# A change to a kernel

A Trainium2 kernel in Tile. Each change is traced through the code before it is run; then its result is given, and at the end why.

## The inputs

The reference program's inputs, by name, type and shape:

~~~text
x: float32 [32, 128, 128]
ctx_1024: float32 [32, 128, 128]
mask_1x1xSxS2_if1: int32 [1, 1, 128, 128]
L0_attn_w_qkv: float32 [384, 128]
L0_attn_w_out: float32 [128, 128]
L0_xattn_Wq: float32 [128, 128]
L0_xattn_bq: float32 [128]
L0_xattn_Wk: float32 [128, 128]
L0_xattn_bk: float32 [128]
L0_xattn_Wv: float32 [128, 128]
L0_xattn_bv: float32 [128]
L0_xattn_Wo: float32 [128, 128]
L0_xattn_bo: float32 [128]
L0_ffn_Wq: float32 [128, 128]
L0_ffn_Wk: float32 [128, 128]
L0_ffn_Wv: float32 [128, 128]
L0_ffn_Wo: float32 [128, 128]
L0_ffn_Wff: float32 [128, 128]
L1_attn_w_qkv: float32 [128, 384]
L1_xattn_Wq: float32 [128, 128]
L1_xattn_bq: float32 [128]
L1_xattn_Wk: float32 [128, 128]
L1_xattn_bk: float32 [128]
L1_xattn_Wv: float32 [128, 128]
L1_xattn_bv: float32 [128]
L1_xattn_Wo: float32 [128, 128]
L1_xattn_bo: float32 [128]
L1_ffn_W_up: float32 [64, 1024]
L1_ffn_A_up: float32 [64, 64, 32]
L1_ffn_B_up: float32 [64, 64, 32]
L1_ffn_scale_up: float32 [1]
L1_ffn_bias_up: float32 [4096]
L1_ffn_W_down: float32 [64, 4096]
L1_ffn_A_down: float32 [64, 32, 64]
L1_ffn_B_down: float32 [64, 32, 64]
L1_ffn_scale_down: float32 [1]
L1_ffn_bias_down: float32 [1024]
L2_attn_w_in: float32 [384, 128]
L2_attn_b_in: float32 [384]
L2_attn_conv_w: float32 [384, 3]
L2_attn_conv_b: float32 [384]
L2_attn_w1: float32 [64, 33]
L2_attn_b1: float32 [64]
L2_attn_w2: float32 [256, 64]
L2_attn_b2: float32 [256]
L2_attn_filt_bias: float32 [2, 128]
L2_attn_filt_decay: float32 [2, 128]
L2_attn_w_out: float32 [128, 128]
L2_attn_b_out: float32 [128]
L2_xattn_W_q: float32 [128, 128]
L2_xattn_b_q: float32 [128]
L2_xattn_W_k: float32 [128, 128]
L2_xattn_b_k: float32 [128]
L2_xattn_W_v: float32 [128, 128]
L2_xattn_b_v: float32 [128]
L2_xattn_W_out: float32 [128, 128]
L2_xattn_b_out: float32 [128]
L2_ffn_W1: float32 [512, 128]
L2_ffn_b1: float32 [512]
L2_ffn_W2: float32 [128, 512]
L2_ffn_b2: float32 [128]
L2_ffn_scale: float32 []
L3_attn_Wq: float32 [128, 1024]
L3_attn_Wk: float32 [128, 1024]
L3_attn_Wv: float32 [128, 1024]
L3_attn_W_pre_th: float32 [16, 16]
L3_attn_W_post_th: float32 [16, 16]
L3_attn_mem_k: float32 [16, 4, 64]
L3_attn_mem_v: float32 [16, 4, 64]
L3_attn_head_scale_params: float32 [1, 16, 1, 1]
L3_attn_Wg: float32 [128, 1024]
L3_attn_bg: float32 [1024]
L3_attn_Wo: float32 [1024, 128]
L3_xattn_wq: float32 [128, 128]
L3_xattn_bq: float32 [128]
L3_xattn_wk: float32 [128, 128]
L3_xattn_bk: float32 [128]
L3_xattn_wv: float32 [128, 128]
L3_xattn_bv: float32 [128]
L3_ffn_Wqkv: float32 [6, 128, 3072]
L3_ffn_q_scale: float32 [6, 64]
L3_ffn_k_scale: float32 [6, 64]
L3_ffn_Wo: float32 [6, 1024, 128]
L3_ffn_ln_g: float32 [6, 128]
L3_ffn_ln_b: float32 [6, 128]
L3_ffn_W1: float32 [6, 128, 682]
L3_ffn_b1: float32 [6, 682]
L3_ffn_W2: float32 [6, 341, 128]
L3_ffn_b2: float32 [6, 128]
~~~

## The kernel

This version passes the check below. Parts that the changes do not touch are left out, as marked.

~~~python
import math
from contextlib import ExitStack
import ml_dtypes
import numpy as np
import concourse.bacc as bacc
import concourse.bass as bass
import concourse.tile as tile
from concourse import mybir
from concourse.bass_utils import run_bass_kernel_spmd
from concourse.masks import make_identity
F32 = mybir.dt.float32
BF16 = mybir.dt.bfloat16
# ... lines 13 to 16 left out
AX = mybir.AxisListType
PSUM = bass.MemoryType.PSUM
DRAM = bass.MemoryType.DRAM
NB = 32
S = 128
# ... lines 22 to 53 left out
def _cols(i):
# ... lines 55 to 62 left out
    for j in range(3):
        rows = slice(j * 128, (j + 1) * 128)
# ... lines 65 to 92 left out
def _constants():
    p = np.arange(128)
    f = np.float32
    bf = ml_dtypes.bfloat16
# ... lines 97 to 101 left out
    small = [
        (p[:, None] % 32 // 8 == np.arange(4)),
        (p[:, None] // 32 == np.arange(4)),
        (p[:, None] // 64 == np.arange(2)),
        (p[:, None] % 32),
        (p[:, None] % 64),
        (p[:, None] // 4 == np.arange(32)),
        (p[:, None] // 2 == np.arange(64)),
        (p[:, None] % 8 == np.arange(8)),
        (p[:, None] == 2 * np.arange(8) + 1),
        (p[:, None] == np.arange(4)),
    ]
    c["small"] = np.concatenate([a.astype(f) for a in small], axis=1)
    c["big"] = np.stack([
        (p[:, None] + p[None, :] == 127),
        (p[:, None] + 1 == p[None, :]),
        (p[None, :] // 8 % 4 == p[:, None] // 32),
        (p[:, None] % 4 == p[None, :] // 32),
        (p[:, None] % 2 == p[None, :] // 64),
    ], axis=1).astype(f)
    q, k = p[:, None], p[None, :]
    causal = np.where(k > q, f(-125.0), f(0.0))
    band = np.where((k > q) | (q > k + 32), f(-1.0e30), f(0.0))
# ... lines 125 to 130 stand in the diff
    fr = t[:, None] * inv[None, :]
    fr = np.concatenate([fr, fr], -1)
    base = ((half + f(0.4 * 64)) / f(1.4 * 64)).astype(f)
    power = (t - 64) / f(16)
    sc = np.power(base[None, :], power[:, None]).astype(f)
    sc = np.concatenate([sc, sc], -1)
    sgn = np.where(np.arange(64) < 32, f(-1), f(1))
    cos, sin = np.cos(fr).astype(f), (np.sin(fr) * sgn).astype(f)
    c["rot"] = np.stack([np.stack([cos * sc, sin * sc], 1), np.stack([cos / sc, sin / sc], 1)], 1).astype(f)
    return {"c_" + n: np.ascontiguousarray(v) for n, v in c.items()}
SMALL = {}
_at = 0
for _n, _w in (("m4", 4), ("r4", 4), ("h2", 2), ("j32", 1), ("j64", 1), ("g32", 32), ("t64", 64), ("a8", 8),
# ... lines 144 to 146 left out
BIG = {n: j for j, n in enumerate(("anti", "shift", "bd", "lup", "ldn"))}
def _layout(i):
    mats, cols, rows = _mats(i), _cols(i), _rows(i)
    a = {
        "x": i["x"], "ctx": i["ctx_1024"],
        "mask": np.asarray(i["mask_1x1xSxS2_if1"]).reshape(128, 128),
        "mats": np.stack(list(mats.values()), axis=1),
        "cols": np.stack(list(cols.values()), axis=1),
        "rows": np.stack(list(rows.values()))[None],
    }
    wu = np.asarray(i["L1_ffn_W_up"]).reshape(64, 8, 128).transpose(2, 1, 0)
    a["wup"] = wu
    wd = np.asarray(i["L1_ffn_W_down"]).reshape(64, 64, 64).transpose(1, 2, 0)
    a["wdn"] = np.concatenate([wd, wd], axis=0)
    bu = np.asarray(i["L1_ffn_bias_up"]).reshape(64, 64)
    a["bup"] = np.concatenate([bu, bu], axis=0)
    a["bdn"] = np.tile(np.asarray(i["L1_ffn_bias_down"]).reshape(8, 128), (16, 1))
    au = np.asarray(i["L1_ffn_A_up"]).reshape(64, 64, 8, 4).transpose(0, 3, 2, 1).reshape(64, 32, 64)
    bu = np.asarray(i["L1_ffn_B_up"]).transpose(0, 2, 1)
    a["tup"] = np.concatenate([au, bu], axis=2).reshape(64 * 32, 128)
    ad = np.asarray(i["L1_ffn_A_down"]).reshape(64, 8, 4, 64).transpose(0, 3, 2, 1).reshape(64, 64, 32)
    bd = np.asarray(i["L1_ffn_B_down"]).transpose(0, 2, 1)
    a["tdn"] = np.concatenate([ad, bd], axis=2).reshape(64 * 64, 64)
    a["fw1"] = np.asarray(i["L2_attn_w1"]).T
    a["fw2"] = np.asarray(i["L2_attn_w2"]).T
    b2 = np.asarray(i["L2_ffn_b2"])
    z = np.zeros((128, 4), b2.dtype)
    z[:, 0] = b2
    a["lb"] = np.stack([np.asarray(i["L2_ffn_b1"]), z.reshape(512)])
    a["aw"] = np.concatenate([np.asarray(i[f"L3_attn_W{n}"]) for n in "qkvg"], axis=1)
    a["awo"] = np.asarray(i["L3_attn_Wo"]).reshape(8, 128, 128).transpose(1, 0, 2)
    a["abg"] = np.asarray(i["L3_attn_bg"]).reshape(1, 1024)
    pre = np.repeat(np.asarray(i["L3_attn_W_pre_th"]).T, 8, axis=0)
# ... lines 180 to 185 stand in the diff
    a["dwo"] = np.asarray(i["L3_ffn_Wo"]).reshape(DEPTH, 8, 128, 128).transpose(0, 2, 1, 3)
    w1 = np.asarray(i["L3_ffn_W1"])
    a["dw1"] = w1
    w2 = np.asarray(i["L3_ffn_W2"])
    w2 = np.concatenate([w2, np.asarray(i["L3_ffn_b2"])[:, None], np.zeros((DEPTH, 384 - 342, 128), w2.dtype)], axis=1)
    a["dw2"] = w2.reshape(DEPTH, 3, 128, 128).transpose(0, 2, 1, 3)
    qs = np.stack([np.asarray(i["L3_ffn_q_scale"]), np.asarray(i["L3_ffn_k_scale"])], axis=1)
    a["dqs"] = np.stack([qs, np.concatenate([qs[..., 32:], qs[..., :32]], -1)], axis=2).reshape(1, DEPTH * 256)
    a.update(_constants())
    return {n: np.ascontiguousarray(v) for n, v in a.items()}, list(mats), list(cols), list(rows)
class General:
    def __init__(self, ctx, tc, i, out, names):
        self.tc, self.nc, self.i, self.out = tc, tc.nc, i, out
        nc = self.nc
        mats, cols, rows = names
        self.mat_at = {n: j for j, n in enumerate(mats)}
        self.col_at = {n: j for j, n in enumerate(cols)}
        self.row_at = {n: j for j, n in enumerate(rows)}
        cp = self.cp = ctx.enter_context(tc.tile_pool(name="const", bufs=1))
        self.X = cp.tile([128, NB, 128], F32, name="X")
# ... lines 206 to 214 left out
        self.rows = load("rows")
        self.big = load("c_big")
        self.ident = cp.tile([128, 128], F32, name="ident")
        make_identity(nc, self.ident)
        self.identh = cp.tile([128, 2, 128], BF16, name="identh")
        nc.vector.tensor_copy(self.identh[:, 0, :], self.ident)
        nc.vector.tensor_scalar(self.identh[:, 1, :], self.ident, 80.0, None, ALU.mult)
# ... lines 222 to 225 left out
        self.mv = cp.tile([128, NB, 2], F32, name="mv")
        self.rstd = cp.tile([128, NB], F32, name="rstd")
    def load_x(self):
        for g in range(4):
            self.nc.sync.dma_start(out=self.X[:, 8 * g:8 * g + 8, :],
                                   in_=self.i["x"][8 * g:8 * g + 8].rearrange("b s d -> s b d"))
    def pools(self, es, pre=""):
        self.sp = es.enter_context(self.tc.tile_pool(name=pre + "small", bufs=4))
        self.ps2 = es.enter_context(self.tc.tile_pool(name=pre + "ps2", bufs=2, space=PSUM))
        self.ps1 = es.enter_context(self.tc.tile_pool(name=pre + "ps1", bufs=4, space=PSUM))
    general = True
    def run(self):
# ... lines 238 to 246 stand in the diff
        if self.general:
            self.l3_ffn()
    def all(self, pre=""):
        with ExitStack() as es:
# ... lines 251 to 257 stand in the diff
    def row(self, n):
        return self.rows[0:1, self.row_at[n], :]
    def sm(self, n):
        a, b = SMALL[n]
        return self.small[:, a:b]
    def bg(self, n):
        return self.big[:, BIG[n], :]
    def p1(self, shape, name="p1"):
        return self.ps1.tile(shape, F32, tag="p1", name=name)
    def p2(self, shape, name="p2"):
        return self.ps2.tile(shape, F32, tag="p2", name=name)
    def mm(self, out, lhsT, rhs, start=True, stop=True):
        self.nc.tensor.matmul(out, lhsT=lhsT, rhs=rhs, start=start, stop=stop)
    def stats(self, src, b):
        st = self.sp.tile([128, 6], F32, tag="bnst", name="bnst")
        self.nc.vector.bn_stats(st, src)
        self.nc.vector.bn_aggr(self.mv[:, b, :], st)
    def rstds(self, lo=0, hi=NB):
        r = self.rstd[:, lo:hi]
        self.nc.scalar.activation(r, self.mv[:, lo:hi, 1], AF.Sqrt, bias=self.eps)
        self.nc.vector.reciprocal(r, r)
    def norm4(self, wk, src, b4, name="xn"):
        xn = wk.tile([128, 4, 128], F32, tag=name, name=name)
        for j in range(4):
            b = 4 * b4 + j
            self.nc.vector.tensor_scalar(xn[:, j, :], src[:, b, :], self.mv[:, b, 0:1],
                                         self.rstd[:, b:b + 1], ALU.subtract, ALU.mult)
        return xn
    def trans4(self, wk, t, name="xnT"):
        p = self.p1([128, 512])
        for j in range(4):
            self.nc.tensor.transpose(p[:, 128 * j:128 * j + 128], t[:, j, :], self.ident)
        o = wk.tile([128, 512], F32, tag=name, name=name)
        self.nc.vector.tensor_copy(o, p)
        return o
    def addx(self, b, y):
        self.nc.vector.tensor_tensor(self.X[:, b, :], self.X[:, b, :], y, ALU.add)
        self.stats(self.X[:, b, :], b)
    def context(self, cx):
        nc = self.nc
        self.ctxT = cx.tile([128, NB * 128], F32, name="ctxT")
        with self.tc.tile_pool(name="ctxin", bufs=2) as wk:
            for g in range(8):
                t = wk.tile([128, 4, 128], F32, tag="ct", name="ct")
                nc.sync.dma_start(out=t, in_=self.i["ctx"][4 * g:4 * g + 4].rearrange("b s d -> s b d"))
                p = self.p1([128, 512])
                for j in range(4):
                    nc.tensor.transpose(p[:, 128 * j:128 * j + 128], t[:, j, :], self.ident)
                nc.scalar.copy(self.ctxT[:, 512 * g:512 * g + 512], p)
    def mha(self, pre, cross, scale, causal=False, mask=None, out=True):
        nc, tc = self.nc, self.tc
        ob = f"{pre}_bo" in self.row_at
        with ExitStack() as es:
            wk = es.enter_context(tc.tile_pool(name=pre, bufs=2))
            one = es.enter_context(tc.tile_pool(name=pre + "1", bufs=1))
# ... lines 313 to 323 left out
            for b4 in range(NB // 4):
# ... lines 325 to 328 left out
                qT = wk.tile([128, 512], F32, tag="qT", name="qT")
# ... lines 330 to 346 left out
                vp = self.p1([128, 512])
# ... lines 348 to 412 left out
    def l0_ffn(self):
        nc, tc = self.nc, self.tc
        scale = 128.0 ** -0.5
        with ExitStack() as es:
            wk = es.enter_context(tc.tile_pool(name="L0f", bufs=2))
            one = es.enter_context(tc.tile_pool(name="L0f1", bufs=1))
            Z = one.tile([128, NB, 128], F32, name="Z")
            ss = one.tile([128, NB], F32, name="ss")
            self.rstds()
            for b4 in range(NB // 4):
# ... lines 423 to 425 left out
                kT = wk.tile([128, 512], F32, tag="kT", name="kT")
# ... lines 427 to 434 left out
                vp = self.p1([128, 512])
# ... lines 436 to 490 left out
        q = wk.tile([128, 128], F32, tag="sq", name="sq")
        self.nc.scalar.activation(q, y, AF.Square, accum_out=out)
    def l2scale(self, ss):
        nc = self.nc
        nc.scalar.activation(ss, ss, AF.Sqrt)
        nc.vector.tensor_scalar(ss, ss, 1e-12, None, ALU.max)
        nc.vector.reciprocal(ss, ss)
# ... lines 498 to 517 left out
        R = wk.tile([128, 2, G, 2], F32, tag="R" + kind, name="R")
# ... lines 519 to 531 left out
    def l1_ffn(self):
        nc, tc, i = self.nc, self.tc, self.i
        with ExitStack() as es:
            wk = es.enter_context(tc.tile_pool(name="L1f", bufs=2))
            one = es.enter_context(tc.tile_pool(name="L1f1", bufs=1))
# ... lines 537 to 645 left out
    def l2_attn(self):
        nc, tc, i = self.nc, self.tc, self.i
        with ExitStack() as es:
            wk = es.enter_context(tc.tile_pool(name="L2a", bufs=2))
            one = es.enter_context(tc.tile_pool(name="L2a1", bufs=1))
            dr = es.enter_context(tc.tile_pool(name="L2ad", bufs=1, space=DRAM))
            flt = dr.tile([2, 128, 256], F32, name="flt")
            with tc.tile_pool(name="L2af", bufs=1) as fp:
# ... lines 654 to 722 left out
            tz = es.enter_context(tc.tile_pool(name="L2at", bufs=3))
            for n, (src, gate, dst) in enumerate(((V, X0, X0), (X0, X1, X1))):
                for c in range(8):
                    T = tz.tile([128, 16, 128], F32, tag="T", name="T")
# ... lines 727 to 742 left out
    def l2_ffn(self):
        nc, tc, i = self.nc, self.tc, self.i
        sc4 = self.col("scale_lora")[0:4]
        with ExitStack() as es:
            wk = es.enter_context(tc.tile_pool(name="L2f", bufs=2))
            one = es.enter_context(tc.tile_pool(name="L2f1", bufs=1))
# ... lines 749 to 796 left out
    def l3_xattn(self):
        nc, tc = self.nc, self.tc
        scale = 128.0 ** -0.5
        with ExitStack() as es:
            wk = es.enter_context(tc.tile_pool(name="L3x", bufs=2))
            self.rstds()
            for b4 in range(NB // 4):
                xnT = self.trans4(wk, self.norm4(wk, self.X, b4))
                kvT = self.ctxT[:, 512 * b4:512 * b4 + 512]
                qp = self.p1([128, 512])
                self.mm(qp, self.mat("L3x_q"), xnT)
                qT = wk.tile([128, 512], F32, tag="qT", name="qT")
                nc.scalar.activation(qT, qp, AF.Identity, bias=self.col("L3x_bq"))
                kp = self.p1([128, 512])
                self.mm(kp, self.mat("L3x_k"), kvT)
                kT = wk.tile([128, 512], F32, tag="kT", name="kT")
                nc.vector.tensor_scalar(kT, kp, self.col("L3x_bk"), None, ALU.add)
                vp = self.p1([128, 4, 128])
                sp = self.p1([128, 4, 128], "sp")
                for j in range(4):
                    c = slice(128 * j, 128 * j + 128)
                    self.mm(vp[:, j, :], kvT[:, c], self.mat("L3x_v"), stop=False)
                    self.mm(vp[:, j, :], self.ones, self.row("L3x_bv"), start=False)
                    self.mm(sp[:, j, :], qT[:, c], kT[:, c])
                v = wk.tile([128, 4, 128], F32, tag="v", name="v")
                nc.scalar.copy(v, vp)
                mx = wk.tile([128, 4], F32, tag="mx", name="mx")
                nc.vector.tensor_reduce(mx, sp, AX.X, ALU.max)
                t = wk.tile([128, 4, 128], F32, tag="t", name="t")
                nc.vector.tensor_tensor(t, sp, mx.unsqueeze(2).to_broadcast([128, 4, 128]), ALU.subtract)
                nc.scalar.activation(t, t, AF.Exp, scale=scale)
                rs = wk.tile([128, 4], F32, tag="rs", name="rs")
                nc.vector.tensor_reduce(rs, t, AX.X, ALU.add)
                nc.vector.reciprocal(rs, rs)
                PT = self.trans4(wk, t, "PT")
                for j in range(4):
                    b = 4 * b4 + j
                    y = self.p1([128, 128], "y")
                    self.mm(y, PT[:, 128 * j:128 * j + 128], v[:, j, :])
                    nc.vector.scalar_tensor_tensor(self.X[:, b, :], y, rs[:, j:j + 1], self.X[:, b, :],
                                                   ALU.mult, ALU.add)
                    self.stats(self.X[:, b, :], b)
    def l3_attn(self):
        nc, tc, i = self.nc, self.tc, self.i
        J = 132
        with ExitStack() as es:
            wk = es.enter_context(tc.tile_pool(name="L3a", bufs=1))
            w2 = es.enter_context(tc.tile_pool(name="L3a2", bufs=2))
            one = es.enter_context(tc.tile_pool(name="L3a1", bufs=1))
            dr = es.enter_context(tc.tile_pool(name="L3ad", bufs=2, space=DRAM))
            aw = one.tile([128, 4, 1024], F32, name="aw")
            nc.sync.dma_start(out=aw, in_=i["aw"].rearrange("d (w e) -> d w e", w=4))
            awo = one.tile([128, 8, 128], F32, name="awo")
# ... lines 850 to 852 left out
            hide = one.tile([128, 16 * J], F32, name="hide")
            nc.sync.dma_start(out=hide, in_=i["c_mem"])
            ath = one.tile([128, 48], F32, name="ath")
# ... lines 856 to 859 left out
            mix1 = one.tile([128, 16, 8], F32, name="mix1")
# ... lines 861 to 863 left out
            mix2 = one.tile([128, 16, 8], F32, name="mix2")
# ... lines 865 to 867 left out
            mk = w2.tile([4, 16, 64], F32, tag="raw", name="mk")
            nc.sync.dma_start(out=mk, in_=i["amk"].rearrange("m (h d) -> m h d", h=16))
            sq = wk.tile([4, 16, 64], F32, tag="sq", name="msq")
            nc.vector.tensor_tensor(sq, mk, mk, ALU.mult)
            ss = w2.tile([4, 16], F32, tag="ss", name="mss")
# ... lines 873 to 886 left out
                    ss = w2.tile([128, 2, 32], F32, tag="ss", name="ss")
                    for e in range(2):
                        x = xnT[:, 256 * pair + 128 * e:256 * pair + 128 * e + 128]
                        raw = w2.tile([128, 32, 64], F32, tag="raw", name="raw")
# ... lines 891 to 894 left out
                            sq = wk.tile([128, 16, 64], F32, tag="sq", name="sq")
# ... lines 896 to 904 left out
    def l3_attn_one(self, b, wk, w2, dr, raw, rn, x, aw, awo, abg, hide, mv, mix1, mix2, kT):
        nc = self.nc
        J = 132
        nc.gpsimd.tensor_tensor(raw, raw, rn.unsqueeze(2).to_broadcast([128, 32, 64]), ALU.mult)
        flat = raw.rearrange("p h d -> p (h d)")
        qT = wk.tile([128, 8, 128], F32, tag="qT", name="qT")
        for w, dst in ((0, qT), (1, kT[:, :, 4:J])):
# ... lines 912 to 917 left out
        dots = wk.tile([128, 8, 2, J], F32, tag="dots", name="dots")
        for c0, n in ((0, 3), (3, 3), (6, 2)):
# ... lines 920 to 926 left out
        scr = dr.tile([128, 16, J], F32, tag="scr", name="scr")
        nc.sync.dma_start(out=scr.rearrange("i g j -> i (g j)"), in_=dots.rearrange("p c e j -> p (c e j)"))
        rows = wk.tile([128, 16, J], F32, tag="rows", name="rows")
# ... lines 930 to 932 left out
        e2 = wk.tile([128, 16, J], F32, tag="e2", name="e2")
        ef = e2.rearrange("p b j -> p (b j)")
        for c0 in (0, 1024, 2048):
# ... lines 936 to 942 left out
        top = w2.tile([128, 9, 8], F32, tag="top", name="top")
        thr = w2.tile([128, 9, 8], F32, tag="thr", name="thr")
        mx = w2.tile([128, 16], F32, tag="mx", name="mx")
        nc.vector.tensor_reduce(mx[:, 0:B0], e2[:, 0:B0, 0:8 * B0 + 4], AX.X, ALU.max)
        for ib in range(B0, 16):
# ... lines 948 to 950 left out
            work = w2.tile([128, J], F32, tag="work", name="work")
            for r in range(7):
                nc.vector.match_replace(out=work[:, 0:n], in_to_replace=m8, in_values=cur, imm_value=-3.4e38)
                cur, m8 = work[:, 0:n], thr[:, ib - B0, :]
                nc.vector.max(m8, cur)
        nc.vector.tensor_copy(mx[:, B0:16], top[:, :, 0])
        ex = wk.tile([128, 16, J], F32, tag="ex", name="ex")
        nc.vector.tensor_tensor(ex, e2, mx.unsqueeze(2).to_broadcast([128, 16, J]), ALU.subtract)
        nc.scalar.activation(ex, ex, AF.Exp)
        kept = e2[:, B0:16, :]
# ... lines 961 to 966 left out
        aT = wk.tile([128, 16, 16, 8], F32, tag="aT", name="aT")
        aM = wk.tile([4, 16, 16, 8], F32, tag="aM", name="aM")
# ... lines 969 to 975 left out
        th = wk.tile([128, 1024], F32, tag="th", name="th")
        vp = self.p2([128, 1024], "vp")
# ... lines 978 to 981 left out
        gp = self.p2([128, 1024], "gp")
# ... lines 983 to 986 left out
        nc.scalar.activation(th, gp, AF.Tanh, scale=0.5)
# ... lines 988 to 1010 left out
    def l3_ffn(self):
        nc, tc, i = self.nc, self.tc, self.i
        with ExitStack() as es:
            one = es.enter_context(tc.tile_pool(name="L3f1", bufs=1))
# ... lines 1015 to 1029 left out
            for l in range(DEPTH):
# ... lines 1031 to 1042 left out
                with tc.tile_pool(name=f"L3fa{l}", bufs=2) as wk:
                    self.band_layer(wk, Z, zs2, va2, wqkv, wo, tab)
                with tc.tile_pool(name=f"L3ff{l}", bufs=2) as wk:
                    self.gated_layer(wk, Z, l, w1, w2)
    def band_layer(self, wk, Z, zs2, va2, wqkv, wo, tab):
        nc = self.nc
        for b4 in range(NB // 4):
# ... lines 1050 to 1055 left out
            for pair in range(2):
                ss = wk.tile([128, 2, 32], F32, tag="ss", name="ss")
                raws = []
                for e in range(2):
                    x = zs[:, 2 * pair + e, :]
                    raw = wk.tile([128, 32, 64], F32, tag="raw", name="raw")
                    for w in range(2):
                        pp = self.p2([128, 16, 64], "qk")
# ... lines 1064 to 1066 left out
                        sq = wk.tile([128, 16, 64], F32, tag="sq", name="sq", bufs=1)
# ... lines 1068 to 1083 left out
    def band_one(self, b, wk, Z, x, raw, rn, va, wqkv, wo):
        nc = self.nc
        nc.gpsimd.tensor_tensor(raw, raw, rn.unsqueeze(2).to_broadcast([128, 32, 64]), ALU.mult)
        flat = raw.rearrange("p h d -> p (h d)")
# ... lines 1088 to 1094 left out
        vp = self.p2([128, 16, 64], "vp")
# ... lines 1096 to 1128 left out
    def gated_layer(self, wk, Z, l, w1, w2):
# ... lines 1130 to 1142 left out
        for b4 in range(NB // 4):
# ... lines 1144 to 1155 left out
            for c in range(3):
                m = min(128, 341 - 128 * c)
                gp = self.p1([128, 512], "gp")
# ... lines 1159 to 1168 left out
            for j in range(4):
                for c, (u, m) in enumerate(us):
# ... lines 1171 to 1173 left out
            nc.vector.tensor_tensor(z, z, y, ALU.add)
            if l == DEPTH - 1:
                x = self.X[:, 4 * b4:4 * b4 + 4, :]
                nc.gpsimd.tensor_tensor(x, x, z, ALU.add)
class Fast(General):
    LOW, HIGH = 1.0e-20, 1.0e25
    general = False
    def __init__(self, *a):
        super().__init__(*a)
        nc, cp = self.nc, self.cp
        self.cert = cp.tile([128, 2, 16], F32, name="cert")
        nc.vector.memset(self.cert, 1.0)
        self.bandT = cp.tile([128, 4, 128], BF16, name="bandT")
        nc.gpsimd.memset(self.bandT, 0.0)
        for sign, base in ((1, 0), (-1, 32)):
            nc.gpsimd.affine_select(out=self.bandT, in_=self.bandT, pattern=[[0, 4], [sign, 128]],
                                    compare_op=ALU.is_ge, fill=-1.0e30, base=base, channel_multiplier=-sign)
        self.bandT = self.bandT.rearrange("p c q -> p (c q)")
        self.ncert = 0
# ... lines 1193 to 1199 stand in the diff
    def look(self, recip):
        for f, op in enumerate((ALU.min, ALU.max)):
            self.nc.vector.tensor_reduce(self.cert[:, f, self.ncert:self.ncert + 1], recip, AX.XY, op)
        self.ncert += 1
    def verdict(self):
        nc = self.nc
        ext = self.cp.tile([128, 2], F32, name="ext")
        nc.vector.tensor_reduce(ext[:, 0:1], self.cert[:, 0, :], AX.X, ALU.min)
        nc.vector.tensor_reduce(ext[:, 1:2], self.cert[:, 1, :], AX.X, ALU.max)
        nc.vector.tensor_scalar(ext[:, 0:1], ext[:, 0:1], 1.0 / self.HIGH, None, ALU.is_ge)
        nc.vector.tensor_scalar(ext[:, 1:2], ext[:, 1:2], 1.0 / self.LOW, None, ALU.is_le)
        good = self.cp.tile([128, 1], F32, name="good")
# ... lines 1212 to 1215 left out
        with self.tc.tile_pool(name="psv", bufs=1, space=PSUM) as ps:
# ... lines 1217 to 1220 left out
    def mha(self, pre, cross, scale, causal=False, mask=None, out=True):
        if self.general:
            return super().mha(pre, cross, scale, causal, mask, out)
        nc, tc = self.nc, self.tc
        ob = f"{pre}_bo" in self.row_at
        with ExitStack() as es:
            wk = es.enter_context(tc.tile_pool(name=pre, bufs=2))
            one = es.enter_context(tc.tile_pool(name=pre + "1", bufs=1))
# ... lines 1229 to 1236 left out
            if mask is not None:
# ... lines 1238 to 1242 left out
                mp = self.p1([128, 128], "mp")
# ... lines 1244 to 1251 left out
            if cross:
# ... lines 1253 to 1255 left out
                tp = self.p1([128, 1], "bv")
# ... lines 1257 to 1264 left out
            for b4 in range(NB // 4):
# ... lines 1266 to 1284 left out
                kT = wk.tile([128, 512], F32, tag="kT", name="kT")
# ... lines 1286 to 1289 left out
                vp = self.p1([128, 512])
# ... lines 1291 to 1298 left out
                for j2 in range(2):
# ... lines 1300 to 1323 left out
                    tp = self.p1([128, 2, 2, 2, 2, 4, 8], "tp")
# ... lines 1325 to 1348 left out
    def rsqrt(self, wk, v, name):
        nc, n = self.nc, v.shape[-1]
        y = wk.tile([128, n], F32, tag="ry" + name, name="ry")
        t = wk.tile([128, n], F32, tag="rt" + name, name="rt")
        yi = y.bitcast(I32)
        nc.vector.tensor_scalar(yi, v.bitcast(I32), 1, None, ALU.logical_shift_right)
        nc.vector.tensor_scalar(yi, yi, -1.0, 1597463007.0, ALU.mult, ALU.add)
        for _ in range(3):
            nc.vector.tensor_tensor(t, y, y, ALU.mult)
            nc.vector.scalar_tensor_tensor(t, t, -0.5, v, ALU.mult, ALU.mult)
            nc.vector.scalar_tensor_tensor(y, t, 1.5, y, ALU.add, ALU.mult)
        return y
    def l3_ffn(self):
# ... lines 1362 to 1364 left out
        N, G = DEPTH * NB, DEPTH * NB // 4
        with ExitStack() as es:
            one = es.enter_context(tc.tile_pool(name="L3f1", bufs=1))
            wt = es.enter_context(tc.tile_pool(name="L3fw", bufs=2))
            wk = es.enter_context(tc.tile_pool(name="L3f", bufs=2))
            p2 = es.enter_context(tc.tile_pool(name="L3fp2", bufs=3, space=PSUM))
# ... lines 1371 to 1373 left out
            def banks(shape, name):
                return p2.tile(shape, F32, tag="b", name=name)
# ... lines 1376 to 1390 left out
            W, S, F = {}, {}, {}
# ... lines 1392 to 1415 left out
            def queries(n):
                wqkv, tab = W[n // NB][0], W[n // NB][4]
                x = zs2[n // 4 % 2][:, n % 4, :]
                raw = wk.tile([128, 32, 64], F32, tag="raw", name="raw", bufs=3)
                ss = wk.tile([128, 32], F32, tag="ss", name="ss")
                for w in range(2):
                    pp = banks([128, 16, 64], "qk")
                    for u in range(2):
                        c = 1024 * w + 512 * u
                        self.mm(pp[:, 8 * u:8 * u + 8, :], x, wqkv[:, c:c + 512])
                    sq = wk.tile([128, 16, 64], F32, tag="sq", name="sq", bufs=1)
                    nc.scalar.activation(sq, pp, AF.Square)
                    r = raw[:, 16 * w:16 * w + 16, :]
                    t = wk.tile([128, 16, 2, 32], F32, tag="rt", name="rt", bufs=1)
                    swap = bass.AP(pp.tensor, pp.offset + 32, [list(pp.ap[0]), [64, 16], [-32, 2], [1, 32]])
                    nc.vector.tensor_tensor(t, swap, tab[:, w, 1, :].rearrange("p (o d) -> p o d", o=2).unsqueeze(1)
                                            .to_broadcast([128, 16, 2, 32]), ALU.mult)
                    nc.vector.tensor_tensor(r, pp, tab[:, w, 0, :].unsqueeze(1).to_broadcast([128, 16, 64]), ALU.mult)
                    nc.gpsimd.tensor_tensor(r, r, t.rearrange("p h o d -> p h (o d)"), ALU.add)
                    nc.vector.tensor_reduce(ss[:, 16 * w:16 * w + 16], sq, AX.X, ALU.add)
                S[n] = {"raw": raw, "ss": ss}
            def scaled(n):
                s = S[n]
                v = wk.tile([128, 32], F32, tag="ssv", name="ssv")
                nc.vector.tensor_scalar(v, s["ss"], 1e-24, None, ALU.max)
                rn = self.rsqrt(wk, v, "s")
                nc.gpsimd.tensor_tensor(s["raw"], s["raw"], rn.unsqueeze(2).to_broadcast([128, 32, 64]), ALU.mult)
            def turned(n):
                s = S[n]
                wqkv = W[n // NB][0]
                flat = s["raw"].rearrange("p h d -> p (h d)")
# ... lines 1447 to 1453 left out
                vp = banks([128, 16, 64], "vp")
# ... lines 1455 to 1459 left out
            def scores(n):
# ... lines 1461 to 1463 left out
                for f in range(2):
# ... lines 1465 to 1473 left out
                    nc.scalar.activation(P.rearrange("p h q -> p (h q)"), sc.rearrange("p e c q -> p (e c q)"), AF.Exp,
                                         scale=8.0)
# ... lines 1476 to 1509 left out
            def ff_norm(g):
# ... lines 1511 to 1516 left out
                mv = wk.tile([128, 4, 2], F32, tag="fmv", name="fmv")
# ... lines 1518 to 1537 left out
            def ff_up(g):
# ... lines 1539 to 1541 left out
                for c in range(3):
                    m = min(128, 341 - 128 * c)
                    gp = bank([128, 512], "gp")
# ... lines 1545 to 1556 left out
            def ff_down(g):
                l = g // 8
                w2, us = W[l][3], F.pop(g)["u"]
                y = bank([128, 4, 128], "fy")
                for j in range(4):
                    for c, u in enumerate(us):
                        m = (128, 128, 86)[c]
                        self.mm(y[:, j, :], u[0:m, 128 * j:128 * j + 128], w2[0:m, c, :], start=c == 0, stop=c == 2)
                b = slice(4 * (g % 8), 4 * (g % 8) + 4)
                z = Z[:, b, :]
                nc.vector.tensor_tensor(z, z, y, ALU.add)
                if l == DEPTH - 1:
                    x = self.X[:, b, :]
                    nc.gpsimd.tensor_tensor(x, x, z, ALU.add)
            weights(0)
            shifted(0)
            for t in range(N + 12):
                for fn, lag in ((projected, 5), (values, 4), (scores, 3), (turned, 2), (scaled, 1), (queries, 0)):
                    n = t - lag
                    if 0 <= n < N:
                        if fn is queries and n % NB == NB - 4 and n // NB + 1 < DEPTH:
                            weights(n // NB + 1)
                        fn(n)
                for fn, lag in ((ff_down, 6 + 3), (ff_up, 6 + 2), (ff_turn, 6 + 1), (ff_norm, 6)):
                    n = t - lag
                    if n >= 0 and n % 4 == 3 and n < N:
# ... lines 1583 to 1588 stand in the diff
    nc = tc.nc
    k = Fast(ctx, tc, i, out, names)
    k.all()
    bad = k.verdict()
    with tc.If(nc.values_load(bad, min_val=0, max_val=1) > 0):
        k.general = True
        k.load_x()
        General.all(k, "g")
    for g in range(4):
        nc.sync.dma_start(out=out[8 * g:8 * g + 8].rearrange("b s d -> s b d"), in_=k.X[:, 8 * g:8 * g + 8, :])
def kernel(**inputs):
    nc = bacc.Bacc("TRN2", target_bir_lowering=False, num_devices=1)
    arrays, *names = _layout({n: np.asarray(v) for n, v in inputs.items()})
    aps = {n: nc.dram_tensor(f"in_{n}", a.shape, mybir.dt.from_np(a.dtype), kind="ExternalInput").ap()
           for n, a in arrays.items()}
    out = nc.dram_tensor("out_x", (NB, S, D), F32, kind="ExternalOutput").ap()
    with tile.TileContext(nc) as tc, ExitStack() as ctx:
# ... lines 1606 to 1608 left out
~~~

## The check

Each version is built for the chip and then run in the instruction-level simulator with its race detector on. The run must end, and the outputs must be finite and agree with the reference within bounds. A version can fail by a data race, a semaphore race, a deadlock, NaN or inf, wrong values, a read of memory that it has not written, or a refusal by the build. The simulator fills memory that was never written with NaN and refuses most reads of bytes that still belong to an earlier tile. Tile gives a tile its slot at its first write; tiles of one tag take their slots in the order in which the code first writes them, while other ready work may be reordered; a deadlock over slots is found when the kernel is built.

## Change 1, to the kernel above

~~~diff
--- before.py
+++ after.py
@@ -125,6 +125,15 @@
     c["half"] = np.concatenate([np.tile(causal, (1, 4)), np.tile(band, (1, 4))], axis=1).astype(bf)
     a, ib, j = (p % 8)[:, None, None], np.arange(16)[None, :, None], np.arange(132)[None, None, :]
     c["mem"] = np.where(8 * ib + a < j - 4, f(FMASK), f(0.0)).reshape(128, 16 * 132)
+    hide = np.full((128, 1360), -1.0e30, f)
+    for ib in range(16):
+        w = 32 * (ib // 4) + 36
+        at = (0, 144, 416, 832)[ib // 4] + (ib % 4) * w
+        hide[:, at:at + w] = np.where((8 * ib + p % 8)[:, None] < np.arange(w)[None] - 4, f(-1.0e30), f(0.0))
+    c["hide"] = hide.astype(bf)
+    c["hide2"] = 2 * c["hide"][:, 348:1096].astype(f)
+    c["pick"] = np.where(p[:, None] % 8 + 5 == np.arange(16), f(-1), f(0))
+    c["own"] = (p[:, None] // 8 == np.arange(16)).astype(f)
     half = np.arange(0, 64, 2, dtype=f)
     inv = (f(1.0) / np.power(f(10000.0), half / f(64))).astype(f)
     t = p.astype(f)
@@ -180,6 +189,9 @@
     post = np.repeat(np.asarray(i["L3_attn_W_post_th"]).T, 8, axis=0)
     hs = np.broadcast_to(np.asarray(i["L3_attn_head_scale_params"]).reshape(1, 16), (128, 16))
     a["ath"] = np.concatenate([pre, post, hs], axis=1)
+    a["abgT"] = np.asarray(i["L3_attn_bg"]).reshape(8, 128).T
+    mv = np.asarray(i["L3_attn_mem_v"]).transpose(1, 0, 2).reshape(4, 1024)
+    a["amvr"] = np.tile(np.concatenate([mv, np.zeros_like(mv)]), (16, 1))
     a["amk"] = np.asarray(i["L3_attn_mem_k"]).transpose(1, 0, 2).reshape(4, 1024)
     a["amv"] = np.asarray(i["L3_attn_mem_v"]).transpose(1, 0, 2).reshape(4, 1024)
     a["dqkv"] = i["L3_ffn_Wqkv"]
@@ -238,9 +250,7 @@
         for b in range(NB):
             self.stats(self.X[:, b, :], b)
         with self.tc.tile_pool(name="ctxT", bufs=1) as cx:
-            self.mats = cx.tile([128, len(self.mat_at), 128], F32, name="mats")
-            for part in (slice(0, 8), slice(8, None)):
-                self.nc.scalar.dma_start(out=self.mats[:, part, :], in_=self.i["mats"][:, part, :])
+            self.some_mats(cx, 0, len(self.mat_at))
             self.context(cx)
             for s in STAGES:
                 getattr(self, s)()
@@ -251,7 +261,13 @@
             self.pools(es, pre)
             self.run()
     def mat(self, n):
-        return self.mats[:, self.mat_at[n], :]
+        return self.mats[:, self.mat_at[n] - self.mat_lo, :]
+    def some_mats(self, cx, lo, hi):
+        self.mat_lo = lo
+        self.mats = cx.tile([128, hi - lo, 128], F32, name="mats")
+        for a, b in ((0, min(8, hi - lo)), (8, hi - lo)):
+            if b > a:
+                self.nc.scalar.dma_start(out=self.mats[:, a:b, :], in_=self.i["mats"][:, lo + a:lo + b, :])
     def col(self, n):
         j = self.col_at[n]
         return self.cols[:, j:j + 1]
@@ -1193,7 +1209,16 @@
     def all(self):
         with ExitStack() as es:
             self.pools(es)
-            self.run()
+            with self.tc.tile_pool(name="ctxT", bufs=1) as cx:
+                self.some_mats(cx, 0, self.mat_at["L3x_q"])
+                self.context(cx)
+                for s in STAGES[:-2]:
+                    getattr(self, s)()
+            self.l3_attn()
+            with self.tc.tile_pool(name="ctxT2", bufs=1) as cx:
+                self.some_mats(cx, self.mat_at["L3x_q"], len(self.mat_at))
+                self.context(cx)
+                self.l3_xattn()
         with ExitStack() as es:
             self.sp = es.enter_context(self.tc.tile_pool(name="small2", bufs=4))
             self.l3_ffn()
@@ -1583,6 +1608,251 @@
                         fn(n // 4)
                 if t % 4 == 3 and t + 1 < N:
                     shifted((t + 1) // 4)
+    WID = (36, 68, 100, 132)
+    AT = [sum((36, 68, 100, 132)[:q]) * 4 for q in range(4)]
+    PAT = (0, 144, 416, 832)
+    def l3_attn(self):
+        if self.general:
+            return super().l3_attn()
+        nc, tc, i = self.nc, self.tc, self.i
+        J, WID, AT, PAT = 132, self.WID, self.AT, self.PAT
+        with ExitStack() as es:
+            wk = es.enter_context(tc.tile_pool(name="L3a", bufs=2))
+            one = es.enter_context(tc.tile_pool(name="L3a1", bufs=1))
+            dr = es.enter_context(tc.tile_pool(name="L3ad", bufs=2, space=DRAM))
+            aw = one.tile([128, 4, 1024], F32, name="aw")
+            nc.sync.dma_start(out=aw, in_=i["aw"].rearrange("d (w e) -> d w e", w=4))
+            awo = one.tile([128, 8, 128], F32, name="awo")
+            nc.sync.dma_start(out=awo, in_=i["awo"])
+            hb = one.tile([128, 8], F32, name="hb")
+            nc.sync.dma_start(out=hb, in_=i["abgT"])
+            nc.vector.tensor_scalar(hb, hb, 0.5, None, ALU.mult)
+            hide = one.tile([128, 1360], BF16, name="hide")
+            nc.sync.dma_start(out=hide, in_=i["c_hide"])
+            hide2 = one.tile([128, 748], F32, name="hide2")
+            nc.sync.dma_start(out=hide2, in_=i["c_hide2"])
+            pick = one.tile([128, 16], F32, name="pick")
+            nc.sync.dma_start(out=pick, in_=i["c_pick"])
+            own = one.tile([128, 16], F32, name="own")
+            nc.sync.dma_start(out=own, in_=i["c_own"])
+            mvr = one.tile([128, 1024], F32, name="mvr")
+            nc.sync.dma_start(out=mvr, in_=i["amvr"])
+            ath = one.tile([128, 48], F32, name="ath")
+            nc.sync.dma_start(out=ath, in_=i["ath"])
+            a8 = self.sm("a8").unsqueeze(1).to_broadcast([128, 16, 8])
+            mix1 = one.tile([128, 16, 8], F32, name="mix1")
+            nc.vector.scalar_tensor_tensor(mix1, ath[:, 0:16].unsqueeze(2).to_broadcast([128, 16, 8]), 10.0, a8,
+                                           ALU.mult, ALU.mult)
+            nc.vector.scalar_tensor_tensor(ath[:, 16:32], ath[:, 16:32], 0.5, ath[:, 32:48], ALU.mult, ALU.mult)
+            mix2 = one.tile([128, 16, 8], F32, name="mix2")
+            nc.vector.tensor_tensor(mix2, ath[:, 16:32].unsqueeze(2).to_broadcast([128, 16, 8]), a8, ALU.mult)
+            mix1, mix2 = (m.rearrange("p h a -> p (h a)") for m in (mix1, mix2))
+            kT2 = [one.tile([128, 8, J], F32, name=f"kT{j}") for j in range(2)]
+            mk = wk.tile([4, 16, 64], F32, tag="raw", name="mk")
+            nc.sync.dma_start(out=mk, in_=i["amk"].rearrange("m (h d) -> m h d", h=16))
+            sq = wk.tile([4, 16, 64], F32, tag="sq", name="msq", bufs=1)
+            nc.vector.tensor_tensor(sq, mk, mk, ALU.mult)
+            ss = wk.tile([4, 16], F32, tag="mss", name="mss", bufs=1)
+            nc.vector.tensor_reduce(ss, sq, AX.X, ALU.add)
+            self.l2scale(ss)
+            nc.vector.tensor_tensor(mk, mk, ss.unsqueeze(2).to_broadcast([4, 16, 64]), ALU.mult)
+            p = self.p1([128, 8, 4])
+            mkf = mk.rearrange("m h d -> m (h d)")
+            for c in range(8):
+                nc.tensor.transpose(p[:, c, :], mkf[:, 128 * c:128 * c + 128], self.ident[0:4, 0:4])
+            for k in kT2:
+                nc.vector.tensor_copy(k[:, :, 0:4], p)
+            aT2 = [one.tile([128, 16, 16, 8], F32, name=f"aT{j}") for j in range(2)]
+            exm2 = [one.tile([128, 16, 8], F32, name=f"exm{j}") for j in range(2)]
+            t16_2 = [one.tile([128, 7, 16], F32, name=f"t16{j}") for j in range(2)]
+            for j in range(2):
+                nc.gpsimd.memset(aT2[j], 0.0)
+                nc.gpsimd.memset(exm2[j], 0.0)
+                nc.gpsimd.memset(t16_2[j], 3.0e38)
+            den = one.tile([128, NB, 16], F32, name="den")
+            self.rstds()
+            X, S = {}, {}
+            def seg(t, ib, lo, n, at=PAT):
+                q = ib // 4
+                a = at[q] + (ib % 4) * WID[q] + lo
+                return t[:, a:a + n]
+            def four(t, q, lo, n, at=PAT):
+                return t[:, at[q]:at[q] + 4 * WID[q]].rearrange("p (b j) -> p b j", b=4)[:, :, lo:lo + n]
+            def normed(g):
+                X[g] = self.trans4(wk, self.norm4(wk, self.X, g))
+            def queries(n):
+                x = X[n // 4][:, 128 * (n % 4):128 * (n % 4) + 128]
+                raw = wk.tile([128, 32, 64], F32, tag="raw", name="raw")
+                ss = wk.tile([128, 32], F32, tag="ss", name="ss")
+                for w in range(2):
+                    pp = self.p2([128, 16, 64], "qk")
+                    for u in range(2):
+                        self.mm(pp[:, 8 * u:8 * u + 8, :], x, aw[:, w, 512 * u:512 * u + 512])
+                    sq = wk.tile([128, 16, 64], F32, tag="sq", name="sq", bufs=1)
+                    nc.scalar.activation(sq, pp, AF.Square)
+                    nc.scalar.copy(raw[:, 16 * w:16 * w + 16, :], pp)
+                    nc.vector.tensor_reduce(ss[:, 16 * w:16 * w + 16], sq, AX.X, ALU.add)
+                nc.vector.tensor_scalar(ss, ss, 1e-24, None, ALU.max)
+                rn = self.rsqrt(wk, ss, "s")
+                nc.gpsimd.tensor_tensor(raw, raw, rn.unsqueeze(2).to_broadcast([128, 32, 64]), ALU.mult)
+                S[n] = {"raw": raw}
+            def dots(n):
+                flat = S[n]["raw"].rearrange("p h d -> p (h d)")
+                qT = wk.tile([128, 8, 128], F32, tag="qT", name="qT", bufs=1)
+                kT = kT2[n % 2]
+                for w, dst in ((0, qT), (1, kT[:, :, 4:J])):
+                    for u in range(2):
+                        p = self.p1([128, 4, 128])
+                        for c in range(4):
+                            o = 1024 * w + 512 * u + 128 * c
+                            nc.tensor.transpose(p[:, c, :], flat[:, o:o + 128], self.ident)
+                        nc.scalar.copy(dst[:, 4 * u:4 * u + 4, :], p)
+                d = wk.tile([128, 8, 2, J], F32, tag="dots", name="dots", bufs=1)
+                for c0, m in ((0, 3), (3, 3), (6, 2)):
+                    p = self.p2([128, 2, 512], "dp")
+                    for c in range(m):
+                        for e in range(2):
+                            r = slice(64 * e, 64 * e + 64)
+                            self.mm(p[:, e, J * c:J * c + J], qT[r, c0 + c, :], kT[r, c0 + c, :])
+                    nc.scalar.copy(d[:, c0:c0 + m].rearrange("p c e j -> p e c j"),
+                                   p[:, :, 0:J * m].rearrange("p e (c j) -> p e c j", j=J))
+                scr = dr.tile([16, 8, 1344], F32, tag="scr", name="scr")
+                g = d.rearrange("p c e j -> p (c e) j")
+                for ib in range(16):
+                    a = AT[ib // 4] + (ib % 4) * WID[ib // 4]
+                    nc.sync.dma_start(out=scr[:, :, a:a + WID[ib // 4]].rearrange("g a j -> a g j"),
+                                      in_=g[8 * ib:8 * ib + 8, :, 0:WID[ib // 4]])
+                rows = wk.tile([128, 1344], F32, tag="rows", name="rows")
+                nc.sync.dma_start(out=rows, in_=scr.rearrange("g a j -> (g a) j"))
+                S[n] = {"rows": rows}
+            def mixed(n):
+                s = S[n]
+                rows = s["rows"]
+                e2 = wk.tile([128, 1360], F32, tag="e2", name="e2")
+                ex = wk.tile([128, 1360], F32, tag="ex", name="ex", bufs=3)
+                for u, parts in enumerate((((0, 0, 416), (416, 0, 400)), ((816, 0, 264), (1080, 0, 264)))):
+                    p = self.p2([128, 2, 512], "mp")
+                    for v, (at, _, m) in enumerate(parts):
+                        w = 416 if u == 0 else 264
+                        h = (416 * v if u == 0 else 832 + 264 * v)
+                        self.mm(p[:, v, 0:w], self.identh[:, 0, :], hide[:, h:h + w], stop=False)
+                        self.mm(p[:, v, 0:m], mix1, rows[:, at:at + m], start=False)
+                    w = 416 if u == 0 else 264
+                    dst = slice(0, 832) if u == 0 else slice(832, 1360)
+                    nc.scalar.activation(ex[:, dst].rearrange("p (v j) -> p v j", v=2), p[:, :, 0:w], AF.Exp)
+                    nc.scalar.copy(e2[:, dst].rearrange("p (v j) -> p v j", v=2), p[:, :, 0:w])
+                neg = wk.tile([128, 748], F32, tag="neg", name="neg")
+                nc.gpsimd.tensor_tensor(neg, hide2, e2[:, 348:1096], ALU.subtract)
+                s.update(e2=e2, ex=ex, neg=neg)
+            def ranked(n):
+                s = S[n]
+                t16 = t16_2[n % 2]
+                top = wk.tile([128, 2, 8], F32, tag="top", name="top")
+                thr = wk.tile([128, 7], F32, tag="thr", name="thr")
+                for ib in range(7, 14):
+                    m = 8 * ib + 12
+                    a = PAT[ib // 4] + (ib % 4) * WID[ib // 4] - 348
+                    cur = s["neg"][:, a:a + m]
+                    R = ib - 6
+                    for r in range(R):
+                        at = 8 * ((R - r) % 2)
+                        nc.vector.max(t16[:, ib - 7, at:at + 8], cur)
+                        if r < R - 1:
+                            nc.vector.match_replace(out=cur, in_to_replace=t16[:, ib - 7, at:at + 8], in_values=cur,
+                                                    imm_value=-3.4e38)
+                for ib in (14, 15):
+                    cur = seg(s["e2"], ib, 0, 8 * ib + 12)
+                    work = wk.tile([128, J], F32, tag="work", name="work")
+                    for r in range(8):
+                        nc.vector.max(top[:, ib - 14, :], cur)
+                        if r < 7:
+                            nc.vector.match_replace(out=work[:, 0:8 * ib + 12], in_to_replace=top[:, ib - 14, :],
+                                                    in_values=cur, imm_value=-3.4e38)
+                            cur = work[:, 0:8 * ib + 12]
+                sel = wk.tile([128, 7, 16], F32, tag="sel", name="sel")
+                nc.vector.tensor_tensor(sel, t16, pick.unsqueeze(1).to_broadcast([128, 7, 16]), ALU.mult)
+                nc.vector.tensor_reduce(thr, sel, AX.X, ALU.add)
+                s.update(thr=thr, top=top)
+            def kept(n):
+                s = S[n]
+                e2, ex, d = s["e2"], s["ex"], den[:, n, :]
+                for q, m in ((0, 4), (1, 3)):
+                    nc.vector.tensor_reduce(d[:, 4 * q:4 * q + m], four(ex, q, 0, WID[q])[:, 0:m], AX.X, ALU.add)
+                for ib in range(7, 16):
+                    m = 8 * ib + 12
+                    t = s["thr"][:, ib - 7:ib - 6] if ib < 14 else s["top"][:, ib - 14, 7:8]
+                    nc.vector.scalar_tensor_tensor(seg(ex, ib, 0, m), seg(e2, ib, 0, m), t, seg(ex, ib, 0, m),
+                                                   ALU.is_ge, ALU.mult, accum_out=d[:, ib:ib + 1])
+                nc.vector.reciprocal(d, d)
+                for q in range(4):
+                    for o, lo, m in ((exm2[n % 2][:, 4 * q:4 * q + 4, 0:4], 0, 4),
+                                     (four(ex, q, 4, WID[q] - 4), 4, WID[q] - 4)):
+                        nc.gpsimd.tensor_tensor(o, four(ex, q, lo, m),
+                                                d[:, 4 * q:4 * q + 4].unsqueeze(2).to_broadcast([128, 4, m]), ALU.mult)
+            def spread(n):
+                s = S[n]
+                ex, aT = s["ex"], aT2[n % 2]
+                p = self.p1([128, 128], "am")
+                self.mm(p, exm2[n % 2].rearrange("p b m -> p (b m)"), mix2)
+                am = wk.tile([128, 16, 8], F32, tag="am", name="am", bufs=1)
+                nc.scalar.copy(am, p.rearrange("p (h a) -> p h a", h=16))
+                aM = wk.tile([128, 16, 16, 8], F32, tag="aM", name="aM", bufs=1)
+                nc.gpsimd.tensor_tensor(aM, am.unsqueeze(2).to_broadcast([128, 16, 16, 8]),
+                                        own.unsqueeze(1).unsqueeze(3).to_broadcast([128, 16, 16, 8]), ALU.mult)
+                for q in range(4):
+                    m = 32 * q + 32
+                    p = self.p1([128, 4, 16, 8], "tp")
+                    for v in range(4):
+                        self.mm(p[0:m, v].rearrange("p h a -> p (h a)"), seg(ex, 4 * q + v, 4, m), mix2)
+                    nc.scalar.copy(aT[0:m, :, 4 * q:4 * q + 4, :].rearrange("p h b a -> p b h a"), p[0:m])
+                v = wk.tile([128, 1024], F32, tag="v", name="v")
+                vp = self.p2([128, 1024], "vp")
+                for u in range(2):
+                    c = slice(512 * u, 512 * u + 512)
+                    self.mm(vp[:, c], X[n // 4][:, 128 * (n % 4):128 * (n % 4) + 128], aw[:, 2, c])
+                nc.scalar.copy(v, vp)
+                s.update(aM=aM, v=v)
+            def gates(m):
+                th = wk.tile([128, 8, 256], F32, tag="th", name="th", bufs=1)
+                x = X[m // 2][:, 256 * (m % 2):256 * (m % 2) + 256]
+                for c2 in range(4):
+                    p = self.p1([128, 2, 256], "gp")
+                    for c in range(2):
+                        k = 128 * (2 * c2 + c)
+                        self.mm(p[:, c, :], aw[:, 3, k:k + 128], x)
+                    for c in range(2):
+                        nc.scalar.activation(th[:, 2 * c2 + c, :], p[:, c, :], AF.Tanh, scale=0.5,
+                                             bias=hb[:, 2 * c2 + c:2 * c2 + c + 1])
+                T[m] = th
+            def outputs(n):
+                s = S.pop(n)
+                aT, aM, v = aT2[n % 2], s["aM"], s["v"]
+                op = self.p2([128, 8, 128], "op")
+                for c in range(8):
+                    for k, (w, a) in enumerate(((v, aT), (mvr, aM))):
+                        for e in range(2):
+                            h = 2 * c + e
+                            self.mm(op[64 * e:64 * e + 64, c, :], w[:, 64 * h:64 * h + 64],
+                                    a[:, h].rearrange("p b a -> p (b a)"), start=k == 0, stop=k == 1)
+                o = wk.tile([128, 8, 128], F32, tag="o", name="o", bufs=1)
+                nc.vector.scalar_tensor_tensor(o, T[n // 2][:, :, 128 * (n % 2):128 * (n % 2) + 128], 1.0, op,
+                                               ALU.add, ALU.mult)
+                y = self.p1([128, 128], "y")
+                for c in range(8):
+                    self.mm(y, o[:, c, :], awo[:, c, :], start=c == 0, stop=c == 7)
+                self.addx(n, y)
+            T = {}
+            normed(0)
+            for t in range(NB + 5):
+                if t % 4 == 3 and t + 1 < NB:
+                    normed((t + 1) // 4)
+                for fn, lag in ((mixed, 2), (outputs, 5), (spread, 4), (kept, 3), (dots, 1), (queries, 0), (ranked, 2)):
+                    n = t - lag
+                    if 0 <= n < NB:
+                        if fn is spread and n % 2 == 0:
+                            gates(n // 2)
+                        fn(n)
+            self.look(den)
 STAGES = ("l0_attn", "l0_xattn", "l0_ffn", "l1_attn", "l1_xattn", "l1_ffn", "l2_attn", "l2_xattn", "l2_ffn",
           "l3_attn", "l3_xattn")
 def tile_decoder(ctx, tc, i, out, names):
~~~

### Trace

1. Hunks in order.
- `_constants`: adds `hide` (bf16 [128,1360]), `hide2` ([128,748]), `pick`, `own`.
- `_layout`: adds `abgT` [128,8] and `amvr` [128,1024].
- `General.run`: the mats load moves into `some_mats(cx, 0, len)`.
- `mat`/`some_mats`: adds the offset `mat_lo` and loads a sub-range.
- `Fast.all`: `self.run()` is replaced by an inline sequence with pools `ctxT` and `ctxT2`, and `l3_attn` between them.
- `Fast.l3_attn`: new. Pools `L3a` (bufs 2), `L3a1`, DRAM `L3ad`, PSUM tags `p1` (4 slots of one bank) and `p2` (2 slots of two banks), and a pipeline over `t` in 0..36.

2. What leaves with `self.run()` in `Fast.all`? `run` begins with `for b in range(NB): self.stats(self.X[:, b, :], b)`, which writes `self.mv[:, b, :]` for all 32 b before the first stage. The new `Fast.all` goes from `self.pools(es)` straight to `some_mats`, `context` and `STAGES[:-2]`, with no stats loop. The trailing `if self.general: self.l3_ffn()` was skipped for Fast anyway.

3. Who writes `mv` before its first read on the fast path? `mv = cp.tile([128, NB, 2], ...)` has one printed writer, `bn_aggr(self.mv[:, b, :], st)` in `stats`. The printed callers are `run`, `addx` and the end of `l3_xattn`. `stats` uses `self.sp`, which `pools` creates, so `__init__` cannot call it. `tile_decoder` runs `Fast(...)` and then `k.all()`, with nothing between. `context` writes only `ctxT`. So `mv` is unwritten when `l0_attn` starts.

4. Who reads it first? The body of `mha` is left out at that place. The printed stages show the pattern:
- `l0_ffn` and `l3_xattn` open with `self.rstds()`, which reads `self.mv[:, lo:hi, 1]`. `norm4` then reads `self.mv[:, b, 0:1]`.
- Each stage refreshes `mv` for the next one after it updates X.
- The loop in `run` is the seed for the first stage. Its statistics of the raw input would serve no purpose unless `l0_attn` read them, because `addx` overwrites them later.

So the first `rstds` on ScalarE computes `Sqrt(mv + eps)` on bytes that no instruction wrote. The simulator holds NaN there. `rstd` becomes NaN, `xn` NaN, and then X NaN. This happens on every schedule.

5. Would the fallback repair it? `look` reduces NaN reciprocals into `cert`, and the comparisons in `verdict` might then mark the run bad. The general path reloads X and calls `run`, which seeds `mv`. The Trainium skill does not say how min and max treat NaN. In either case the unwritten read and the NaN occur first, in layer 0. At build time the first access to `mv` is a read of a tile with no earlier write. Tile places a tile at its first write, and the `addx` writes come later in program order, so a refusal at build is a possible form of the same fault.

6. SBUF in `l3_attn`, per partition.
- `one`: aw 16384, awo 4096, hb 32, hide 2720, hide2 2992, pick and own 128, mvr 4096, ath 192, mix 1024, kT 2×4224, aT 2×8192, exm 1024, t16 896, den 2048. About 60.5 KB.
- `wk`: raw 2×8192, sq 4096, xn and xnT 8192, qT 4096, dots 8448, rows 2×5376, e2 2×5440, ex 3×5440, neg 2×2992, work 1056, sel 896, am 512, aM 8192, v 8192, th 8192, o 4096, small about 1.5 KB. About 118 KB.
- The two total about 178 KB, and X adds 16384, giving about 195 KB. `big`, `ident`, `identh`, `bandT` and `mv` add about 5.2 KB.
- `rows`, `cols` and `small` are loaded in lines left out, so the total against about 208 KiB (212,992 B) cannot be formed. The known part is about 200 KB. An overflow is possible and is not shown.

7. Index tables. `AT` = [0, 144, 416, 816] and ends at 816+528 = 1344, which matches `scr` and `rows`. The comprehension uses a literal tuple, so class scope does no harm. `PAT[3]` = 832 ends at 1360.
- `mixed`, u=0, v=1: `hide[416:832]` is written with start into 416 columns. `rows[416:816]` is added on 400 columns. Columns 816..831 hold the fill -1e30 and are written.
- u=1: h = 832 and 1096, rows 816..1080 and 1080..1344. All in bounds.
- Each v is its own bank, so each group's bits stay its own.

8. `scr`: ib=0 writes columns 0:36 and ib=15 writes 1212:1344. The 16 DMAs cover all 1344 columns for 16 g × 8 a. The reload into `rows` reads only written DRAM.

9. `neg` window. For ib=7: 144+3·68−348 = 0, m = 68. For ib=13: 832+132−348 = 616, m = 116, ending at 732 ≤ 748. With ib=7, R=1 writes `t16[..., 8:16]` only. Columns 0:8 keep the memset 3.0e38, and `pick` multiplies them by 0 or −1, which stays finite. Masked entries are −2e30+1e30, also finite.

10. Slot lifetimes in the order mixed, outputs, spread, kept, dots, queries, ranked.
- `xnT` (2 slots): group g+2 is written at t = 4g+7. The last reader of group g is `spread(4g+3)`, at t = 4g+7, but `normed` is traced first in that trip. For g=0, `normed(2)` at t=7 needs the slot of X[0], which `spread(3)` reads later in the same trip.
- The copy in `trans4` on VectorE must therefore wait for the `vp` matmuls of `spread(3)`, which need a `p2` slot.
- In p2 order at t=7, `mp`, `mp`, `op` and `vp` precede. `op` is freed by a VectorE op in `outputs(2)`, and Tile may reorder ready work. The `p1` slot held by `trans4` leaves three others, and a fifth later `p1` tile must wait for that slot: `y`, `am`, `tp`, `tp`, and so on.
- Slots come from a free pool, so three can cycle until `vp` runs. A build deadlock is not established.
- `th`, `aM` and `o` with bufs 1: each reader (`outputs`) is traced before the next writer (`spread`/`gates`). `gates(1)` at t=6 follows `outputs(1)` at t=6, which closes that case.
- `ex` lives from t = n+2 to n+4 with 3 slots, and `mixed(n+3)` comes at n+5. That fits.

11. PSUM groups in `outputs`: e=0 and e=1 write partitions 0:64 and 64:128, which are different quadrants. Per c, the k=0 start and the k=1 add complete before c+1 starts. In `dots`, the row tiles e=0 and e=1 go to separate banks `p[:, e]`. GpSimd operands are all in SBUF.

12. `mat_lo`: `l3_attn` uses no `mat`. `l3_xattn` indexes from `L3x_q` upward. The order of the mats is left out.

13. Weighing. The dropped stats loop is certain on every schedule and is met in the first stage of the fast path, as a read of `mv` bytes never written. A build refusal for space, or over the `xnT` slot, would come earlier but is only possible. The forecast is a failure at the first `rstds`, reported as a read of unwritten memory. NaN on the way is the next most likely label.

Verdict before the run: it reads memory that it has not written, or goes out of bounds (chance of passing: 5 in 100).

### Result

The version read memory that it had not written, or went out of bounds.

~~~text
RuntimeError: Attempt to read data for sbuf tensor mv_85 (id: 16) accessed memory that's uninitialized
~~~

## Trying a fix

Steps 2 to 4 found this: `mv_85 (id: 16)` is `self.mv`, read by the first stage with none of its statistics written. The replacement of `self.run()` in `Fast.all` set it off. The seed loop belongs there, once, before `STAGES[:-2]`; `General.run` still has its own.

~~~diff
--- before.py
+++ after.py
@@ -1210,4 +1210,6 @@
         with ExitStack() as es:
             self.pools(es)
+            for b in range(NB):
+                self.stats(self.X[:, b, :], b)
             with self.tc.tile_pool(name="ctxT", bufs=1) as cx:
                 self.some_mats(cx, 0, self.mat_at["L3x_q"])
~~~

All 32 slices of `mv` are written from X before the first stage, as before the change. `bnst` comes from the existing `small` pool, so no space is added. The failing version was already built and got as far as the simulator, so a space refusal or slot deadlock is unlikely. The new `l3_attn` runs for the first time now. Its tables, `t16` ranks and masks agree on paper, but a race or wrong value there could still show. Chance of passing: 77 in 100.

The patched version passed the check.

The run confirms that the seed loop was missing: with it back, the unwritten read is gone and the check passes, though the patched version was not run on a chip. The patch cures the fault and gives up no part of the change. It orders nothing beyond the 32 writes that the first stage needs. `General.run` keeps its own loop, and no other printed place needs mending.

## Why change 1 failed

The deciding rule comes from the check: a version fails by a read of memory that it has not written. Before the change, the loop at the head of `run` protected the reads of `mv` in `rstds` and `norm4`. The first reader is likely the `Sqrt` in `rstds` within `l0_attn`, whose body is not printed.

A chip's output would likely be wrong too, since layer 0 would normalise with whatever those bytes held. Whether `verdict` would then divert to the general path was not run.

The trace in hindsight. Steps 2 and 3 decided it.

False steps:
- Step 3, "`context` writes only `ctxT`": it also writes the `ct` tiles and `p1` PSUM tiles, though never `mv`.
- Step 4, "`rstd` becomes NaN, `xn` NaN, and then X NaN": the run stopped at the read.
- Step 6, "add about 5.2 KB": 2560+512+512+1024+256 = 4864 B.
- Step 6, "small about 1.5 KB": the `wk` tiles it does not list (`ss`, `mss`, `ry`, `rt`, `top`, `thr`) come to 1016 B.
- Step 6, "`rows`, `cols` and `small` are loaded in lines left out": `self.rows = load("rows")` is printed; only its size is not.
- Step 10, "a fifth later `p1` tile must wait for that slot": with one of the four slots held, three remain. As the step's next point says, slots come from a free pool, so a later tile can take any of the three that is released and need not wait for the held one.
- Step 10, on `o`: its writer is `outputs` itself, not `spread` or `gates`.

Step 4 inferred the reader from left-out `mha` lines, and step 12 rested on the unprinted order of the mats. Step 5's build refusal did not occur. The space doubt (step 6) and the `xnT` slot doubt (step 10) were not faults: the patched version keeps those lines, builds and passes.

To carry over. When an override replaces a call such as `self.run()` with an inlined copy of its body, list every statement of the original and check that each one survives or is no longer needed, above all a seeding loop whose tile the first stage reads.
